# A change to a kernel

A Trainium2 kernel in raw Bass. Each change is traced through the code before it is run; then its result is given, and at the end why.

## The inputs

The reference program's inputs, by name, type and shape:

~~~text
L0_attn_x: float32 [4, 1024, 128]
L0_attn_w_qkv: float32 [128, 384]
L0_attn_b_qkv: float32 [384]
L0_attn_w_out: float32 [128, 128]
L0_attn_b_out: float32 [128]
L0_ffn_gate_w: float32 [16, 128]
L0_ffn_gate_bias: float32 [16]
L0_ffn_Wg: float32 [16, 64, 128]
L0_ffn_Wu: float32 [16, 64, 128]
L0_ffn_Wd: float32 [16, 128, 64]
L0_ffn_Ws_g: float32 [128, 128]
L0_ffn_Ws_u: float32 [128, 128]
L0_ffn_Ws_d: float32 [128, 128]
~~~

## The kernel

This version passes the check below. Parts that the changes do not touch are left out, as marked.

~~~python
from contextlib import ExitStack
import concourse.bass as bass
from concourse import mybir
F32 = mybir.dt.float32
F32R = mybir.dt.float32r
F16 = mybir.dt.float16
BF16 = mybir.dt.bfloat16
ALU = mybir.AluOpType
ACT = mybir.ActivationFunctionType
AX_X = mybir.AxisListType.X
P = 128
B, S, D = 4, 1024, 128
H, HD = 16, 8
HG = H // 4
WINDOW = 32
BLK = 32
NBLK = S // BLK
CH = 512
NCH = S // CH
TPC = CH // P
NT = S // P
BPC = CH // BLK
LOC = CH // (2 * BLK)
E, TOPK, NGRP, TOPG = 16, 4, 4, 2
I = 64
EP = E // 2
NUP = EP + 1
ROUTE_SCALE = 2.5
LN_EPS = 1e-5
Q_SCALE = float(HD) ** -0.5
QTR = 256
ATT, EXP = (0, 1, 2), (3, 4, 5)
ACC, Y = 6, 7
BANKS = 8
LAG_PV = 4
LAG_DOWN = 3
NPROB = 6
NHID = 4
NWT = 3
ROUTE_PARTS = 7
C32 = {"ident": 128, "vmask": HG * BLK, "eye32": BLK, "onerow": 1, "lower": NGRP * NGRP}
CR = {"pairsel": EP * P, "repeat": 4 * P}
C16 = {"q_a": HG * P, "q_b": HG * P, "k_a": HG * P, "k_b": HG * P, "negmax": P}
CBF = {"identb": 128, "win": CH, "win0": CH}
def fields(sizes):
    at, out = 0, {}
    for name, n in sizes.items():
        out[name] = (at, at + n)
        at += n
    return out, at
def global_tiles():
    return [(j, c, max(BLK * j, CH * c), CH * (c + 1) - max(BLK * j, CH * c))
            for j in range(NBLK) for c in range(j // BPC, NCH)]
def global_max_tiles():
    return [(j, c, min(CH, BLK * (j + 1) - CH * c)) for j in range(NBLK) for c in range(j // BPC + 1)]
GT, GM = global_tiles(), global_max_tiles()
SCORES = [len(GT)] + [NBLK // LOC] * (HG - 1)
SCORES_BEFORE = [sum(SCORES[:g]) for g in range(HG + 1)]
MAXES = [len(GM)] + [NBLK // LOC] * (HG - 1)
def cost(s):
    kind = s[0]
    if kind in ("score", "max", "pv") and s[1] == 0:
        cols = (GM if kind == "max" else GT)[s[2]][-1]
        return 60 + cols * (0.9 if kind == "pv" else 0.45)
    return {"up": 1600, "down": 860, "q": 640, "k": 640, "v": 430, "vn": 860, "qsel": 430, "ksel": 430, "qfull": 640,
            "score": 500, "max": 500, "pv": 600, "proj": 860, "outT": 430, "xT": 430, "gate": 860, "cwT": 430}.get(kind, 0)
def merged(a, b):
    at_a, at_b = sum(map(cost, a)) or 1, sum(map(cost, b)) or 1
    out, i, done_a, done_b = [], 0, 0, 0
    for step in a:
        while i < len(b) and (done_b + cost(b[i]) / 2) / at_b <= done_a / at_a:
            done_b += cost(b[i])
            out.append(b[i])
            i += 1
        out.append(step)
        done_a += cost(step)
    return out + b[i:]
def weight_steps():
    return [("weights", kind, lo, min(lo + 4, NUP)) for kind in range(3) for lo in range(0, NUP, 4)]
def prepare_steps(c):
    return [("xT", c), ("q", c), ("k", c), ("vn", c)] + [("v", c, i) for i in range(4)]
def route_steps():
    return [("gate",)] + [("route", i) for i in range(ROUTE_PARTS)]
def heads_ready(g):
    return ([("qsel", g, c) for c in range(NCH)] + [("ksel", g, c) for c in range(NCH)] + [("pads", g)]
            + [("max", g, n) for n in range(MAXES[g])] + [("maxdone", g)])
def attention_steps():
    out = [("qfull", 0, c) for c in range(NCH)]
    for g in range(HG):
        run = []
        for n in range(SCORES[g] + LAG_PV):
            if n < SCORES[g]:
                run.append(("score", g, n))
            if n >= LAG_PV:
                run.append(("pv", g, n - LAG_PV))
        out += merged(run, heads_ready(g + 1) if g + 1 < HG else [])
        out.append(("norm", g))
        if g + 1 < HG:
            out += [("qfull", g + 1, c) for c in range(NCH)]
    return out
def expert_steps(c):
    out = []
    for t in range(NUP + LAG_DOWN):
        if 1 <= t <= NUP:
            out.append(("times", c, t - 1))
        if t < NUP:
            out.append(("up", c, t))
        if t >= LAG_DOWN:
            out.append(("down", c, t - LAG_DOWN))
    return out + [("z", c)]
def batch_steps(more):
    first = [("cwT", c) for c in range(NCH)] + [("hold",)] + expert_steps(0) + [("z2", 0)]
    if more:
        first = merged(first, [("stats",), ("ln", 0), ("ln", 1)])
    out = merged(attention_steps(), first) + [("ctx",)]
    second = expert_steps(1)
    rest = [("z2", 1), ("mul", 1)]
    if not more:
        return out + second[:6] + [("proj", c) for c in range(NCH)] + [("mul", 0)] + second[6:12] + [("outT", 0)] + second[12:] + rest + [("outT", 1)]
    head = second[:3]
    out += head
    ahead = (prepare_steps(0) + [("proj", c) for c in range(NCH)] + [("mul", 0)] + prepare_steps(1) + [("outT", 0)]
             + merged(heads_ready(0), route_steps()))
    behind = second[3:] + [("nothing",)] * 12 + rest + [("nothing",)] * 2
    out += [x for x in merged(ahead, behind) if x[0] != "nothing"] + [("outT", 1)]
    return out
class Section:
    def __init__(self, steps):
        self.steps, self.place = steps, {}
        self.fills, self.empties = [0] * BANKS, [0] * BANKS
        turns = {ATT: 0, EXP: 0}
        for s in steps:
            if s[0] in ("pv", "down") and s[2] == 0:
                self.add(("acc", s[1]) if s[0] == "pv" else ("y", s[1]), ACC if s[0] == "pv" else Y, 0)
            if s[0] in ("pv", "down", "norm", "z", "z2", "ln", "stats", "pads", "maxdone", "hold", "ctx", "route", "times",
                        "mul", "setup"):
                continue
            ring = EXP if s[0] in ("up", "weights") else ATT
            parts = [s] if s[0] != "up" else [s + (x,) for x in ("gate", "weight", "up") if x != "weight" or s[2] < EP]
            for part in parts:
                self.add(part, ring[turns[ring] % len(ring)], 1)
                turns[ring] += 1
    def add(self, tile, bank, signalled):
        self.place[tile] = (bank, self.fills[bank], self.empties[bank])
        self.fills[bank] += signalled
        self.empties[bank] += 1
FIRST = Section([("stats",), ("ln", 0), ("ln", 1), ("setup",), ("small",)] + prepare_steps(0) + prepare_steps(1)
                + merged(heads_ready(0), route_steps() + weight_steps()))
BODY = Section(batch_steps(True))
LAST = Section(batch_steps(False))
class At:
    def __init__(self, section, b):
        self.section, self.b, self.steps = section, b, section.steps
        self.next = 0 if section is FIRST else b + 1
    def bank(self, tile):
        return self.section.place[tile][0]
    def filled(self, tile):
        bank, fills, _ = self.section.place[tile]
        if self.section is FIRST:
            return fills + 1
        return self.b * BODY.fills[bank] + (FIRST.fills[bank] + fills + 1)
    def free(self, tile):
        bank, _, empties = self.section.place[tile]
        if self.section is FIRST:
            return empties + 1
        return self.b * BODY.empties[bank] + (FIRST.empties[bank] + empties + 1)
    def taken(self, tile):
        return self.free(tile) + 1
def build(nc, x, w_qkv, b_qkv, w_out, b_out, gate_w, gate_bias, Wg, Wu, Wd, Ws_g, Ws_u, Ws_d,
          c32, cr, c16, out):
    with ExitStack() as ctx:
        def sb(name, shape, dt=F32):
            return ctx.enter_context(nc.sbuf_tensor(name, shape, dt))
        def sem(name):
            return ctx.enter_context(nc.semaphore(name))
        banks = [ctx.enter_context(nc.psum_tensor(f"bank{i}", [P, CH], F32)) for i in range(BANKS)]
# ... lines 177 to 181 left out
        def const32(name):
            return k32[:, f32at[name][0]:f32at[name][1]]
        def const16(name, g=0):
            return k16[:, f16at[name][0] + g * P:f16at[name][0] + (g + 1) * P]
        def constbf(name):
            return kbf[:, bfat[name][0]:bfat[name][1]]
# ... lines 188 to 219 left out
        xT = sb("xT", [P, S])
        xh = sb("xh", [P, S], F32R)
        xl = sb("xl", [P, S], F32R)
        qkh = sb("qkh", [P, 2, S], F16)
        qkl = sb("qkl", [P, 2, S], F16)
        xT1, xh1, xl1 = sb("xT1", [P, CH]), sb("xh1", [P, CH], F32R), sb("xl1", [P, CH], F32R)
        vbd = sb("vbd", [P, NBLK, HG, 2 * BLK])
        nblk_r = -(-(nfr + nbf) // (HG * 2 * BLK))
        kr = vbd[:, 0:nblk_r].rearrange("p j g c -> p (j g c)")[:, 0:nfr + nbf]
# ... lines 229 to 235 left out
        prob = stage[:].rearrange("p k t m -> p (k t m)")[:, 0:NPROB * CH].rearrange("p (n q) -> p n q", n=NPROB)
        ctxT = sb("ctxT", [P, S])
        denT = sb("denT", [P, S])
        sT = sb("sT", [P, S])
        z = sb("z", [P, S])
        qkf_first = [z, sT]
        qkf_later = [prob[:, NCH * w:NCH * (w + 1), :].rearrange("p n q -> p (n q)") for w in range(2)]
        th = sb("th", [P, NT, E])
        sc = sb("sc", [P, NT, E])
        sfc = sb("sfc", [P, NT, E])
# ... lines 246 to 259 left out
        cwT = sb("cwT", [96, S], F32R)
# ... lines 261 to 265 left out
        emptied = [sem(f"bank{i}_emptied") for i in range(BANKS)]
# ... lines 267 to 279 left out
        lo_ready = sem("lo_ready")
        cw_ready = sem("cw_ready")
        qpad_ready = sem("qpad_ready")
        kpad_ready = sem("kpad_ready")
        max_ready = sem("max_ready")
        maxd_ready = sem("maxd_ready")
        pv_done = sem("pv_done")
        down_done = sem("down_done")
        tz_ready = sem("tz_ready")
        z2_ready = sem("z2_ready")
        ctx_ready = sem("ctx_ready")
        held = sem("held")
        hid_ready = sem("hid_ready")
        tanh_ready = sem("tanh_ready")
        o_ready = sem("o_ready")
        stored = [sem(f"stored{c}") for c in range(NCH)]
        x_v = x.rearrange("b (t p) d -> b p t d", p=P)
        out_v = out.rearrange("b (t p) d -> b p t d", p=P)
        def chunk(c):
            return slice(CH * c, CH * (c + 1))
        def sections(eng, walk):
            walk(At(FIRST, 0))
            with eng.Fori(0, B - 1) as b:
                walk(At(BODY, b))
            walk(At(LAST, B - 1))
        def both_taken(eng, at, kind, g, own=None):
            first, second = at.bank((kind, g, 0)), at.bank((kind, g, 1))
            if first not in (second, own):
                eng.wait_ge(emptied[first], at.taken((kind, g, 0)))
            if second != own:
                eng.wait_ge(emptied[second], at.taken((kind, g, 1)))
# ... lines 311 to 331 left out
            def of_batch(v, b):
                return v[b] if isinstance(b, int) else v[bass.ds(b, 1)].rearrange("a p t d -> p (a t) d")
            def batch(at):
                b = at.b
                if at.section is BODY:
                    sp.wait_ge(xl_ready, NCH * b + NCH)
                    sp.dma_start(xin[:], of_batch(x_v, b + 1)).then_inc(x_loaded, 16)
                for c in range(NCH):
                    sp.wait_ge(stored[c], 16 * b + 16)
                sp.dma_start(xres[:], of_batch(x_v, b)).then_inc(xres_loaded, 16)
                for c in range(NCH):
                    sp.wait_ge(emptied[at.bank(("outT", c))], at.taken(("outT", c)))
                    sp.dma_start(of_batch(out_v, b)[:, TPC * c:TPC * (c + 1), :], xres[:, TPC * c:TPC * (c + 1), :])\
                        .then_inc(stored[c], 16)
# ... lines 346 to 351 left out
        def _(pe):
            def fill(at, tile):
                pe.wait_ge(emptied[at.bank(tile)], at.free(tile))
                return banks[at.bank(tile)]
            def done(at, tile, ins):
                ins.then_inc(filled[at.bank(tile)], 1)
            def parts3(ps, w_hi, w_lo, x_hi, x_lo):
                pe.matmul(ps[:], w_hi, x_hi, start=True, stop=False)
                pe.matmul(ps[:], w_lo, x_hi, start=False, stop=False)
                return pe.matmul(ps[:], w_hi, x_lo, start=False, stop=True)
            def walk(at):
                b, opened = at.b, set()
                for s in at.steps:
# ... lines 365 to 416 left out
                        done(at, s, ins)
                    elif kind == "cwT":
                        c = s[1]
                        pe.wait_ge(cw_ready, b + 1)
                        ps = fill(at, s)
                        for i in range(TPC):
                            ins = pe.transpose(ps[0:E, P * i:P * (i + 1)], cw[:, TPC * c + i, :], ident)
# ... lines 424 to 441 left out
                    elif kind == "max":
                        g, n = s[1], s[2]
                        of = b if g else at.next
                        if n == 0:
                            pe.wait_ge(qpad_ready, of * HG + (g + 1))
                            both_taken(pe, at, "ksel", g, at.bank(s))
                        ps = fill(at, s)
                        if g == 0:
                            j, c, cols = GM[n]
                            last = CH * c + cols == BLK * (j + 1)
                            ins = pe.matmul(ps[:, 0:cols], qpad[:, j, :, :], kall[:, g % 2, CH * c:CH * c + cols],
# ... lines 453 to 467 left out
                    elif kind == "score":
                        g, n = s[1], s[2]
                        if n == 0:
                            both_taken(pe, at, "qfull", g, at.bank(s))
                            pe.wait_ge(kpad_ready, b * HG + (g + 1))
                        ps = fill(at, s)
                        if g == 0:
                            j, c, q0, cols = GT[n]
                            diag = q0 == BLK * j
                            ins = pe.matmul(ps[:, 0:cols], kpad[:, g % 2, j, :, :], qall[:, g % 2, q0:q0 + cols],
# ... lines 478 to 491 left out
                    elif kind == "pv":
# ... lines 493 to 498 left out
                        tile = ("score", g, n)
                        pe.wait_ge(emptied[at.bank(tile)], at.taken(tile))
                        pieces = []
                        if g == 0:
                            j, c, q0, cols = GT[n]
                            spans = [(j, q0, 0, cols)]
                        else:
# ... lines 506 to 512 left out
                                q = to
                        for j, qt, q, col, cols in pieces:
                            r, o = 64 * (qt % 2), QTR * (qt // 2) + q % QTR
                            ins = pe.matmul(acc[r:r + 64, o:o + cols], vbd[:, j, g, :], prob[:, t % NPROB, col:col + cols],
                                            start=r not in opened, stop=False, skip_group_check=True)
                            opened.add(r)
                        ins.then_inc(pv_done, 1)
                    elif kind == "proj":
                        c = s[1]
                        pe.wait_ge(ctx_ready, b * NCH + (c + 1))
                        ps = fill(at, s)
                        done(at, s, pe.matmul(ps[:], wout[:], ctxT[:, chunk(c)], start=True, stop=True))
                    elif kind == "up":
                        c, t = s[1], s[2]
                        x_hi, x_lo = (xh[:, chunk(0)], xl[:, chunk(0)]) if c == 0 else (xh1[:], xl1[:])
                        if c == 1 and t == 0:
                            pe.wait_ge(held, b + 1)
                        gate, up, weight = (s + (x,) for x in ("gate", "up", "weight"))
                        ps = fill(at, gate)
                        done(at, gate, parts3(ps, up_hi[:, 0, t, :], up_lo[:, 0, t, :], x_hi, x_lo))
                        if t < EP:
                            if t == 0:
                                pe.wait_ge(emptied[at.bank(("cwT", c))], at.taken(("cwT", c)))
                            ps = fill(at, weight)
                            done(at, weight, pe.matmul(ps[:], pairsel[:, t, :], cwT[:, chunk(c)], start=True, stop=True))
                        ps = fill(at, up)
                        done(at, up, parts3(ps, up_hi[:, 1, t, :], up_lo[:, 1, t, :], x_hi, x_lo))
                    elif kind == "down":
                        c, t = s[1], s[2]
                        i = NUP * c + t
                        if t == 0:
                            fill(at, ("y", c))
                        if t < EP:
                            pe.wait_ge(hid_ready, b * NCH * EP + (EP * c + t + 1))
                        else:
                            up = ("up", c, t, "up")
                            pe.wait_ge(emptied[at.bank(up)], at.taken(up))
                        pe.matmul(banks[at.bank(("y", c))][:], down_w[:, t, :], hid[:, i % NHID, :],
                                  start=(t == 0), stop=(t == NUP - 1)).then_inc(down_done, 1)
                    elif kind == "outT":
                        c = s[1]
                        pe.wait_ge(o_ready, b * NCH + (c + 1))
                        ps = fill(at, s)
                        for i in range(TPC):
# ... lines 557 to 560 left out
        def _(act):
            def walk(at):
                b = at.b
                for s in at.steps:
                    kind = s[0]
                    if kind == "up":
                        c, t = s[1], s[2]
                        i = NUP * c + t
                        gate, weight = s + ("gate",), s + ("weight",)
                        act.wait_ge(filled[at.bank(gate)], at.filled(gate))
                        if i >= NHID:
                            act.wait_ge(down_done, b * NCH * NUP + (i - NHID + 1))
                        act.activation(hid[:, i % NHID, :], banks[at.bank(gate)][:], ACT.Tanh, scale=0.5).then_inc(tanh_ready, 1)
                        if t < EP:
                            iw = EP * c + t
                            act.wait_ge(filled[at.bank(weight)], at.filled(weight))
                            if iw >= NWT:
                                act.wait_ge(hid_ready, b * NCH * EP + (iw - NWT + 1))
                            act.activation(wrow[:, iw % NWT, :], banks[at.bank(weight)][:], ACT.Copy)\
                                .then_inc(emptied[at.bank(weight)], 1)
                        continue
                    if kind == "z":
                        c = s[1]
                        act.wait_ge(emptied[Y], at.taken(("y", c)))
                        act.activation(tz[:], z[:, chunk(c)], ACT.Tanh, scale=0.5).then_inc(tz_ready, 1)
                        continue
                    if kind == "norm":
                        g = s[1]
                        act.wait_ge(pv_done, b * SCORES_BEFORE[HG] + SCORES_BEFORE[g + 1])
                        for u in range(2):
                            for part, to in enumerate((ctxT, denT)):
                                r = 64 * u + 32 * part
                                ins = act.activation(
                                    to[32 * g:32 * g + 32, :].rearrange("p (v u q) -> p u v q", u=2, q=QTR)[:, u],
                                    banks[ACC][r:r + 32, :].rearrange("p (v q) -> p v q", q=QTR), ACT.Copy)
                        ins.then_inc(emptied[ACC], 1)
                        continue
                    if kind not in ("xT", "q", "k", "gate", "qsel", "ksel", "qfull", "score", "proj"):
                        continue
                    ps, freed = banks[at.bank(s)], emptied[at.bank(s)]
                    act.wait_ge(filled[at.bank(s)], at.filled(s))
                    if kind == "q" and at.section is FIRST and s[1] == 0:
                        act.wait_ge(small_ready, 3)
                    if kind == "xT":
                        act.activation(xT[:, chunk(s[1])], ps[:], ACT.Copy).then_inc(freed, 1)
                    elif kind in ("q", "k"):
                        w, c = "qk".index(kind), s[1]
                        scale, bias = (Q_SCALE, bq[:]) if kind == "q" else (1.0, bias3[:, 1:2])
                        qkf = qkf_first if at.section is FIRST else qkf_later
                        act.activation(qkf[w][:, chunk(c)], ps[:], ACT.Identity, bias=bias, scale=scale)
                        act.activation(qkh[:, w, chunk(c)], ps[:], ACT.Identity, bias=bias, scale=scale).then_inc(freed, 1)
                    elif kind == "gate":
                        act.activation(th[:].rearrange("p t e -> p (t e)"), ps[:, 0:NT * E], ACT.Tanh, scale=0.5)\
                            .then_inc(freed, 1)
                    elif kind == "qsel":
                        act.activation(qtmp[:, chunk(s[2])], ps[:], ACT.Copy).then_inc(freed, 1)
                    elif kind == "ksel":
                        act.activation(kall[:, s[1] % 2, chunk(s[2])], ps[:], ACT.Identity, bias=const32("onerow"))\
                            .then_inc(freed, 1)
                    elif kind == "qfull":
                        act.activation(qall[:, s[1] % 2, chunk(s[2])], ps[:], ACT.Copy).then_inc(freed, 1)
                    elif kind == "score":
                        g, n = s[1], s[2]
                        t = SCORES_BEFORE[g] + n
                        cols = GT[n][3] if g == 0 else CH
                        if t >= NPROB:
                            act.wait_ge(pv_done, b * SCORES_BEFORE[HG] + (t - NPROB + 1))
                        act.activation(prob[:, t % NPROB, 0:cols], ps[:, 0:cols], ACT.Exp).then_inc(freed, 1)
                    elif kind == "proj":
                        act.activation(sT[:, chunk(s[1])], ps[:], ACT.Identity, bias=bs[:], scale=0.5).then_inc(freed, 1)
            sections(act, walk)
        @block.vector
        def _(dve):
            def credits():
                for r in emptied:
                    dve.sem_inc(r, 1)
                for st in stored:
                    dve.sem_inc(st, 16)
                dve.memset(ones_row[:], 1.0).then_inc(small_ready, 1)
# ... lines 640 to 656 left out
            def tt(out_, a, b_, op):
                return dve.tensor_tensor(out_, a, b_, op)
            def ts(out_, a, s1, s2, op0, op1=None):
                return dve.tensor_scalar(out_, a, s1, s2, op0, op1) if op1 else dve.tensor_scalar(out_, a, s1, s2, op0)
            def routing(part):
                def over(a, shape, axis):
                    return a.unsqueeze(axis).broadcast_to(shape)
                NG = [P, NT, NGRP, NGRP]
# ... lines 665 to 743 left out
            def walk(at):
# ... lines 745 to 747 left out
                for s in at.steps:
# ... lines 749 to 782 left out
                        ins.then_inc(qpad_ready, 1)
                    elif kind == "maxdone":
                        g = s[1]
                        if g == 0:
                            dve.drain()
                            tt(mxp[:, 0, BPC:NBLK], mxp[:, 0, BPC:NBLK], mxp[:, 1, BPC:NBLK], ALU.max).then_inc(max_ready, 1)
                        both_taken(dve, at, "ksel", g)
                        for h in range(4):
# ... lines 791 to 795 left out
                    elif kind == "route":
                        if s[1] == 0:
                            dve.wait_ge(emptied[at.bank(("gate",))], at.taken(("gate",)))
                        routing(s[1])
                    elif kind == "hold":
                        for to, of in ((xT1, xT), (xh1, xh)):
                            dve.tensor_copy(to[:], of[:, chunk(1)])
                        dve.tensor_copy(xl1[:], xl[:, chunk(1)]).then_inc(held, 1)
                    elif kind == "ctx":
                        dve.wait_ge(emptied[ACC], at.taken(("acc", HG - 1)))
                        for c in range(NCH):
                            dve.reciprocal(denT[:, chunk(c)], denT[:, chunk(c)]).then_inc(rec_ready, 1)
                    elif kind == "z":
                        c = s[1]
                        dve.wait_ge(down_done, b * NCH * NUP + NUP * (c + 1))
                        tt(z[:, chunk(c)], xT[:, chunk(0)] if c == 0 else xT1[:], banks[Y][:], ALU.add).then_inc(emptied[Y], 1)
                    elif kind == "z2":
                        c = s[1]
                        dve.wait_ge(tz_ready, b * NCH + (c + 1))
                        dve.scalar_tensor_tensor(out=z[:, chunk(c)], in0=tz[:], scalar=1.0, in1=z[:, chunk(c)],
                                                 op0=ALU.add, op1=ALU.mult).then_inc(z2_ready, 1)
                    elif kind == "up":
                        i = NUP * s[1] + s[2]
                        gate = s + ("gate",)
                        dve.wait_ge(tanh_ready, b * NCH * NUP + (i + 1))
                        dve.scalar_tensor_tensor(out=hid[:, i % NHID, :], in0=hid[:, i % NHID, :], scalar=1.0,
                                                 in1=banks[at.bank(gate)][:], op0=ALU.add, op1=ALU.mult)\
                            .then_inc(emptied[at.bank(gate)], 1)
                    elif kind == "times":
                        c, t = s[1], s[2]
                        i = NUP * c + t
                        gate, up = ("up", c, t, "gate"), ("up", c, t, "up")
                        dve.wait_ge(emptied[at.bank(gate)], at.taken(gate))
                        dve.wait_ge(filled[at.bank(up)], at.filled(up))
                        tt(hid[:, i % NHID, :], hid[:, i % NHID, :], banks[at.bank(up)][:], ALU.mult)\
                            .then_inc(emptied[at.bank(up)], 1)
                    elif kind in ("weights", "small", "vn", "v", "cwT", "max", "outT"):
# ... lines 833 to 853 left out
                        elif kind == "v":
                            c, i = s[1], s[2]
                            tt(vbd[:].rearrange("p (t i) g c -> p i t g c", i=4)[:, i, TPC * c:TPC * (c + 1), :, 0:BLK],
                               ps[:].rearrange("p (j g c) -> p j g c", j=4, g=HG),
                               vmask.unsqueeze(1).broadcast_to([P, 4, HG, BLK]), ALU.mult).then_inc(freed, 1)
                        elif kind == "cwT":
                            c = s[1]
                            dve.tensor_copy(cwT[0:E, chunk(c)], ps[0:E, :])
                            dve.drain()
                            tt(cwT[32:32 + E, chunk(c)], ps[0:E, :], cwT[0:E, chunk(c)].bitcast(F32), ALU.subtract).then_inc(freed, 1)
                        elif kind == "max":
                            g, n = s[1], s[2]
                            if g == 0:
                                j, c, cols = GM[n]
                                ins = dve.tensor_reduce(mxp[:, c, j:j + 1], ps[:, 0:cols], AX_X, ALU.max)
                            else:
# ... lines 870 to 879 left out
        def _(pool):
            def walk(at):
# ... lines 882 to 889 left out
                for s in at.steps:
                    kind = s[0]
                    if kind == "stats":
                        pool.wait_ge(var_ready, at.next + 1)
                        pool.tensor_tensor(y0[:], ve[:], half[:], ALU.pow).then_inc(pow_ready, 1)
                    elif kind == "xT":
                        c = s[1]
                        pool.wait_ge(xh_ready, at.next * NCH + (c + 1))
                        pool.tensor_tensor(xl[:, chunk(c)], xT[:, chunk(c)], xh[:, chunk(c)].bitcast(F32), ALU.subtract)\
                            .then_inc(xl_ready, 1)
                    elif kind in ("q", "k"):
                        w, c = "qk".index(kind), s[1]
                        pool.wait_ge(emptied[at.bank(s)], at.taken(s))
                        qkf = qkf_first if at.section is FIRST else qkf_later
                        pool.tensor_tensor(qkl[:, w, chunk(c)], qkf[w][:, chunk(c)], qkh[:, w, chunk(c)], ALU.subtract)\
                            .then_inc(lo_ready, 1)
                    elif kind == "maxdone":
                        g = s[1]
                        if g == 0:
                            pool.wait_ge(max_ready, at.next + 1)
                        else:
                            tile = ("max", g, MAXES[g] - 1)
                            pool.wait_ge(emptied[at.bank(tile)], at.taken(tile))
                        pool.tensor_tensor(maxd[:], mxp[:, 0, :].unsqueeze(2).broadcast_to([P, NBLK, BLK]),
                                           const32("eye32").unsqueeze(1).broadcast_to([P, NBLK, BLK]), ALU.mult)\
# ... lines 915 to 934 left out
_INS = ["L0_attn_x", "L0_attn_w_qkv", "L0_attn_b_qkv", "L0_attn_w_out", "L0_attn_b_out", "L0_ffn_gate_w",
        "L0_ffn_gate_bias", "L0_ffn_Wg", "L0_ffn_Wu", "L0_ffn_Wd", "L0_ffn_Ws_g", "L0_ffn_Ws_u", "L0_ffn_Ws_d"]
_OUTS = [((B, S, D), "float32")]
def constants():
    import numpy as np
    rows, cols = np.arange(P)[:, None], np.arange(P)[None, :]
    head, r = rows // BLK, rows % BLK
    f32 = {
        "ident": rows == cols,
        "vmask": np.tile(head == np.arange(BLK)[None, :] // HD, (1, HG)),
# ... lines 945 to 951 left out
    f32 |= {
        "lower": np.tile((np.arange(NGRP)[None, :] < np.arange(NGRP)[:, None]).reshape(1, -1), (P, 1)),
    }
    feature_head, dim = rows // HD, rows % HD
    def select(g, groups):
        out = np.zeros((P, P), bool)
        for part in groups:
            out |= cols == (feature_head - 4 * g) * BLK + part * HD + dim
        return out & (feature_head // 4 == g)
    f16 = {name: np.concatenate([select(g, groups) for g in range(HG)], 1)
           for name, groups in (("q_a", (0, 2)), ("q_b", (1,)), ("k_a", (0, 1)), ("k_b", (2,)))}
    f16["negmax"] = -1.0 * (cols == head * BLK + 3 * HD)
    c = np.arange(CH)[None, :]
# ... lines 965 to 970 left out
    def packed(parts, sizes, dtype):
        return np.concatenate([np.asarray(parts[n]).astype(dtype) for n in sizes], 1)
    return {"c32": packed(f32, C32, np.float32), "cr": packed(fr | bf, CR | CBF, np.float32),
            "c16": packed(f16, C16, np.float16)}
def kernel(**inputs):
# ... lines 976 to 981 left out
    for name, a in [(n, _np.ascontiguousarray(inputs[n])) for n in _INS] + list(constants().items()):
        arrays[f"in_{name}_dram"] = a
        args.append(nc.dram_tensor(f"in_{name}_dram", a.shape, _mybir.dt.from_np(a.dtype), kind="ExternalInput").ap())
    for i, (shape, dtype) in enumerate(_OUTS):
        dt = _mybir.dt.from_np(_np.dtype(dtype))
        args.append(nc.dram_tensor(f"out_{i}_dram", shape, dt, kind="ExternalOutput").ap())
# ... lines 988 to 992 left out
~~~

## The check

Each version is built for the chip and then run in the instruction-level simulator with its race detector on. The run must end, and the outputs must be finite and agree with the reference within bounds. A version can fail by a data race, a semaphore race, a deadlock, NaN or inf, wrong values, a read of memory that it has not written, or a refusal by the build. The simulator fills memory that was never written with NaN and refuses most reads of bytes that still belong to an earlier tile.

## Change 1, to the kernel above

~~~diff
--- before.py
+++ after.py
@@ -12,6 +12,8 @@
 B, S, D = 4, 1024, 128
 H, HD = 16, 8
 HG = H // 4
+HEADS = (1, 2, 3, 0)
+GLOBAL = HG - 1
 WINDOW = 32
 BLK = 32
 NBLK = S // BLK
@@ -54,16 +56,18 @@
 def global_max_tiles():
     return [(j, c, min(CH, BLK * (j + 1) - CH * c)) for j in range(NBLK) for c in range(j // BPC + 1)]
 GT, GM = global_tiles(), global_max_tiles()
-SCORES = [len(GT)] + [NBLK // LOC] * (HG - 1)
+SCORES = [NBLK // LOC] * (HG - 1) + [len(GT)]
 SCORES_BEFORE = [sum(SCORES[:g]) for g in range(HG + 1)]
-MAXES = [len(GM)] + [NBLK // LOC] * (HG - 1)
+MAXES = [NBLK // LOC] * (HG - 1) + [len(GM)]
 def cost(s):
     kind = s[0]
-    if kind in ("score", "max", "pv") and s[1] == 0:
+    if kind in ("score", "max", "pv") and s[1] == GLOBAL:
         cols = (GM if kind == "max" else GT)[s[2]][-1]
-        return 60 + cols * (0.9 if kind == "pv" else 0.45)
-    return {"up": 1600, "down": 860, "q": 640, "k": 640, "v": 430, "vn": 860, "qsel": 430, "ksel": 430, "qfull": 640,
-            "score": 500, "max": 500, "pv": 600, "proj": 860, "outT": 430, "xT": 430, "gate": 860, "cwT": 430}.get(kind, 0)
+        return 60 + cols * (0.45 if kind == "score" else 0.9)
+    return {"up": 1600, "down": 860, "q": 640, "k": 640, "v": 500, "vn": 860, "qsel": 430, "ksel": 430, "qfull": 640,
+            "score": 500, "max": 600, "pv": 600, "proj": 860, "outT": 430, "xT": 430, "gate": 860, "cwT": 430,
+            "route": 1600, "stats": 2500, "ln": 1500, "pads": 1300, "maxdone": 1500, "ctx": 5200, "norm": 2000,
+            "pause": 1000}.get(kind, 0)
 def merged(a, b):
     at_a, at_b = sum(map(cost, a)) or 1, sum(map(cost, b)) or 1
     out, i, done_a, done_b = [], 0, 0, 0
@@ -77,27 +81,24 @@
     return out + b[i:]
 def weight_steps():
     return [("weights", kind, lo, min(lo + 4, NUP)) for kind in range(3) for lo in range(0, NUP, 4)]
-def prepare_steps(c):
-    return [("xT", c), ("q", c), ("k", c), ("vn", c)] + [("v", c, i) for i in range(4)]
-def route_steps():
-    return [("gate",)] + [("route", i) for i in range(ROUTE_PARTS)]
+def prepare_steps():
+    return ([(kind, c) for c in range(NCH) for kind in ("xT", "q", "k")] + [("gate",)]
+            + merged(heads_ready(0), [("route", i) for i in range(ROUTE_PARTS)]))
+def value_steps():
+    return [step for c in range(NCH) for step in [("vn", c)] + [("v", c, i) for i in range(4)]]
 def heads_ready(g):
     return ([("qsel", g, c) for c in range(NCH)] + [("ksel", g, c) for c in range(NCH)] + [("pads", g)]
             + [("max", g, n) for n in range(MAXES[g])] + [("maxdone", g)])
-def attention_steps():
-    out = [("qfull", 0, c) for c in range(NCH)]
-    for g in range(HG):
-        run = []
-        for n in range(SCORES[g] + LAG_PV):
-            if n < SCORES[g]:
-                run.append(("score", g, n))
-            if n >= LAG_PV:
-                run.append(("pv", g, n - LAG_PV))
-        out += merged(run, heads_ready(g + 1) if g + 1 < HG else [])
-        out.append(("norm", g))
-        if g + 1 < HG:
-            out += [("qfull", g + 1, c) for c in range(NCH)]
-    return out
+def operands(g):
+    return [("qfull", g, c) for c in range(NCH)]
+def run_steps(g):
+    out = []
+    for n in range(SCORES[g] + LAG_PV):
+        if n < SCORES[g]:
+            out.append(("score", g, n))
+        if n >= LAG_PV:
+            out.append(("pv", g, n - LAG_PV))
+    return out + [("norm", g)]
 def expert_steps(c):
     out = []
     for t in range(NUP + LAG_DOWN):
@@ -107,23 +108,20 @@
             out.append(("up", c, t))
         if t >= LAG_DOWN:
             out.append(("down", c, t - LAG_DOWN))
-    return out + [("z", c)]
+    return out
+def gate_steps(c):
+    return [("z", c), ("pause",), ("z2", c)]
+def output_steps():
+    return [("ctx",), ("proj", 0), ("mul", 0), ("proj", 1), ("mul", 1), ("outT", 0), ("outT", 1)]
 def batch_steps(more):
-    first = [("cwT", c) for c in range(NCH)] + [("hold",)] + expert_steps(0) + [("z2", 0)]
+    local = operands(0)
+    for g in range(GLOBAL):
+        local += merged(run_steps(g), heads_ready(g + 1) + operands(g + 1))
+    experts = expert_steps(1) + gate_steps(1)
     if more:
-        first = merged(first, [("stats",), ("ln", 0), ("ln", 1)])
-    out = merged(attention_steps(), first) + [("ctx",)]
-    second = expert_steps(1)
-    rest = [("z2", 1), ("mul", 1)]
-    if not more:
-        return out + second[:6] + [("proj", c) for c in range(NCH)] + [("mul", 0)] + second[6:12] + [("outT", 0)] + second[12:] + rest + [("outT", 1)]
-    head = second[:3]
-    out += head
-    ahead = (prepare_steps(0) + [("proj", c) for c in range(NCH)] + [("mul", 0)] + prepare_steps(1) + [("outT", 0)]
-             + merged(heads_ready(0), route_steps()))
-    behind = second[3:] + [("nothing",)] * 12 + rest + [("nothing",)] * 2
-    out += [x for x in merged(ahead, behind) if x[0] != "nothing"] + [("outT", 1)]
-    return out
+        return (merged(local, experts + [("stats",)]) + merged(run_steps(GLOBAL), [("ln", 0), ("ln", 1)] + prepare_steps())
+                + [("cwT", c) for c in range(NCH)] + merged(output_steps() + value_steps(), expert_steps(0)) + gate_steps(0))
+    return merged(merged(local + run_steps(GLOBAL), experts[:-8]) + output_steps()[:3], experts[-8:]) + output_steps()[3:]
 class Section:
     def __init__(self, steps):
         self.steps, self.place = steps, {}
@@ -133,9 +131,10 @@
             if s[0] in ("pv", "down") and s[2] == 0:
                 self.add(("acc", s[1]) if s[0] == "pv" else ("y", s[1]), ACC if s[0] == "pv" else Y, 0)
             if s[0] in ("pv", "down", "norm", "z", "z2", "ln", "stats", "pads", "maxdone", "hold", "ctx", "route", "times",
-                        "mul", "setup"):
+                        "mul", "setup", "pause"):
                 continue
-            ring = EXP if s[0] in ("up", "weights") else ATT
+            ahead = s[0] in ("qsel", "ksel", "max") and s[1] == 0
+            ring = EXP if s[0] in ("up", "weights", "xT", "q", "k", "gate") or ahead else ATT
             parts = [s] if s[0] != "up" else [s + (x,) for x in ("gate", "weight", "up") if x != "weight" or s[2] < EP]
             for part in parts:
                 self.add(part, ring[turns[ring] % len(ring)], 1)
@@ -144,8 +143,8 @@
         self.place[tile] = (bank, self.fills[bank], self.empties[bank])
         self.fills[bank] += signalled
         self.empties[bank] += 1
-FIRST = Section([("stats",), ("ln", 0), ("ln", 1), ("setup",), ("small",)] + prepare_steps(0) + prepare_steps(1)
-                + merged(heads_ready(0), route_steps() + weight_steps()))
+FIRST = Section([("stats",), ("ln", 0), ("ln", 1), ("setup",), ("small",)] + merged(prepare_steps(), weight_steps())
+                + [("cwT", c) for c in range(NCH)] + merged(value_steps(), expert_steps(0)) + gate_steps(0))
 BODY = Section(batch_steps(True))
 LAST = Section(batch_steps(False))
 class At:
@@ -222,7 +221,6 @@
         xl = sb("xl", [P, S], F32R)
         qkh = sb("qkh", [P, 2, S], F16)
         qkl = sb("qkl", [P, 2, S], F16)
-        xT1, xh1, xl1 = sb("xT1", [P, CH]), sb("xh1", [P, CH], F32R), sb("xl1", [P, CH], F32R)
         vbd = sb("vbd", [P, NBLK, HG, 2 * BLK])
         nblk_r = -(-(nfr + nbf) // (HG * 2 * BLK))
         kr = vbd[:, 0:nblk_r].rearrange("p j g c -> p (j g c)")[:, 0:nfr + nbf]
@@ -237,9 +235,8 @@
         ctxT = sb("ctxT", [P, S])
         denT = sb("denT", [P, S])
         sT = sb("sT", [P, S])
+        qkf = sT[:].rearrange("p (w q) -> p w q", w=2)
         z = sb("z", [P, S])
-        qkf_first = [z, sT]
-        qkf_later = [prob[:, NCH * w:NCH * (w + 1), :].rearrange("p n q -> p (n q)") for w in range(2)]
         th = sb("th", [P, NT, E])
         sc = sb("sc", [P, NT, E])
         sfc = sb("sfc", [P, NT, E])
@@ -288,7 +285,6 @@
         tz_ready = sem("tz_ready")
         z2_ready = sem("z2_ready")
         ctx_ready = sem("ctx_ready")
-        held = sem("held")
         hid_ready = sem("hid_ready")
         tanh_ready = sem("tanh_ready")
         o_ready = sem("o_ready")
@@ -417,7 +413,7 @@
                         done(at, s, ins)
                     elif kind == "cwT":
                         c = s[1]
-                        pe.wait_ge(cw_ready, b + 1)
+                        pe.wait_ge(cw_ready, at.next + 1)
                         ps = fill(at, s)
                         for i in range(TPC):
                             ins = pe.transpose(ps[0:E, P * i:P * (i + 1)], cw[:, TPC * c + i, :], ident)
@@ -446,7 +442,7 @@
                             pe.wait_ge(qpad_ready, of * HG + (g + 1))
                             both_taken(pe, at, "ksel", g, at.bank(s))
                         ps = fill(at, s)
-                        if g == 0:
+                        if g == GLOBAL:
                             j, c, cols = GM[n]
                             last = CH * c + cols == BLK * (j + 1)
                             ins = pe.matmul(ps[:, 0:cols], qpad[:, j, :, :], kall[:, g % 2, CH * c:CH * c + cols],
@@ -471,7 +467,7 @@
                             both_taken(pe, at, "qfull", g, at.bank(s))
                             pe.wait_ge(kpad_ready, b * HG + (g + 1))
                         ps = fill(at, s)
-                        if g == 0:
+                        if g == GLOBAL:
                             j, c, q0, cols = GT[n]
                             diag = q0 == BLK * j
                             ins = pe.matmul(ps[:, 0:cols], kpad[:, g % 2, j, :, :], qall[:, g % 2, q0:q0 + cols],
@@ -499,7 +495,7 @@
                         tile = ("score", g, n)
                         pe.wait_ge(emptied[at.bank(tile)], at.taken(tile))
                         pieces = []
-                        if g == 0:
+                        if g == GLOBAL:
                             j, c, q0, cols = GT[n]
                             spans = [(j, q0, 0, cols)]
                         else:
@@ -513,7 +509,7 @@
                                 q = to
                         for j, qt, q, col, cols in pieces:
                             r, o = 64 * (qt % 2), QTR * (qt // 2) + q % QTR
-                            ins = pe.matmul(acc[r:r + 64, o:o + cols], vbd[:, j, g, :], prob[:, t % NPROB, col:col + cols],
+                            ins = pe.matmul(acc[r:r + 64, o:o + cols], vbd[:, j, HEADS[g], :], prob[:, t % NPROB, col:col + cols],
                                             start=r not in opened, stop=False, skip_group_check=True)
                             opened.add(r)
                         ins.then_inc(pv_done, 1)
@@ -524,26 +520,26 @@
                         done(at, s, pe.matmul(ps[:], wout[:], ctxT[:, chunk(c)], start=True, stop=True))
                     elif kind == "up":
                         c, t = s[1], s[2]
-                        x_hi, x_lo = (xh[:, chunk(0)], xl[:, chunk(0)]) if c == 0 else (xh1[:], xl1[:])
-                        if c == 1 and t == 0:
-                            pe.wait_ge(held, b + 1)
+                        x_hi, x_lo = xh[:, chunk(c)], xl[:, chunk(c)]
                         gate, up, weight = (s + (x,) for x in ("gate", "up", "weight"))
                         ps = fill(at, gate)
                         done(at, gate, parts3(ps, up_hi[:, 0, t, :], up_lo[:, 0, t, :], x_hi, x_lo))
                         if t < EP:
-                            if t == 0:
-                                pe.wait_ge(emptied[at.bank(("cwT", c))], at.taken(("cwT", c)))
+                            if c == 0 and t == 0:
+                                for i in range(NCH):
+                                    pe.wait_ge(emptied[at.bank(("cwT", i))], at.taken(("cwT", i)))
                             ps = fill(at, weight)
                             done(at, weight, pe.matmul(ps[:], pairsel[:, t, :], cwT[:, chunk(c)], start=True, stop=True))
                         ps = fill(at, up)
                         done(at, up, parts3(ps, up_hi[:, 1, t, :], up_lo[:, 1, t, :], x_hi, x_lo))
                     elif kind == "down":
                         c, t = s[1], s[2]
+                        of = b if c else at.next
                         i = NUP * c + t
                         if t == 0:
                             fill(at, ("y", c))
                         if t < EP:
-                            pe.wait_ge(hid_ready, b * NCH * EP + (EP * c + t + 1))
+                            pe.wait_ge(hid_ready, of * NCH * EP + (EP * c + t + 1))
                         else:
                             up = ("up", c, t, "up")
                             pe.wait_ge(emptied[at.bank(up)], at.taken(up))
@@ -566,16 +562,17 @@
                     if kind == "up":
                         c, t = s[1], s[2]
                         i = NUP * c + t
+                        of = b if c else at.next
                         gate, weight = s + ("gate",), s + ("weight",)
                         act.wait_ge(filled[at.bank(gate)], at.filled(gate))
                         if i >= NHID:
-                            act.wait_ge(down_done, b * NCH * NUP + (i - NHID + 1))
+                            act.wait_ge(down_done, of * NCH * NUP + (i - NHID + 1))
                         act.activation(hid[:, i % NHID, :], banks[at.bank(gate)][:], ACT.Tanh, scale=0.5).then_inc(tanh_ready, 1)
                         if t < EP:
                             iw = EP * c + t
                             act.wait_ge(filled[at.bank(weight)], at.filled(weight))
                             if iw >= NWT:
-                                act.wait_ge(hid_ready, b * NCH * EP + (iw - NWT + 1))
+                                act.wait_ge(hid_ready, of * NCH * EP + (iw - NWT + 1))
                             act.activation(wrow[:, iw % NWT, :], banks[at.bank(weight)][:], ACT.Copy)\
                                 .then_inc(emptied[at.bank(weight)], 1)
                         continue
@@ -591,7 +588,7 @@
                             for part, to in enumerate((ctxT, denT)):
                                 r = 64 * u + 32 * part
                                 ins = act.activation(
-                                    to[32 * g:32 * g + 32, :].rearrange("p (v u q) -> p u v q", u=2, q=QTR)[:, u],
+                                    to[32 * HEADS[g]:32 * HEADS[g] + 32, :].rearrange("p (v u q) -> p u v q", u=2, q=QTR)[:, u],
                                     banks[ACC][r:r + 32, :].rearrange("p (v q) -> p v q", q=QTR), ACT.Copy)
                         ins.then_inc(emptied[ACC], 1)
                         continue
@@ -606,8 +603,9 @@
                     elif kind in ("q", "k"):
                         w, c = "qk".index(kind), s[1]
                         scale, bias = (Q_SCALE, bq[:]) if kind == "q" else (1.0, bias3[:, 1:2])
-                        qkf = qkf_first if at.section is FIRST else qkf_later
-                        act.activation(qkf[w][:, chunk(c)], ps[:], ACT.Identity, bias=bias, scale=scale)
+                        if c:
+                            act.wait_ge(lo_ready, at.next * 2 * NCH + (2 * c + w - 1))
+                        act.activation(qkf[:, w, :], ps[:], ACT.Identity, bias=bias, scale=scale)
                         act.activation(qkh[:, w, chunk(c)], ps[:], ACT.Identity, bias=bias, scale=scale).then_inc(freed, 1)
                     elif kind == "gate":
                         act.activation(th[:].rearrange("p t e -> p (t e)"), ps[:, 0:NT * E], ACT.Tanh, scale=0.5)\
@@ -622,7 +620,7 @@
                     elif kind == "score":
                         g, n = s[1], s[2]
                         t = SCORES_BEFORE[g] + n
-                        cols = GT[n][3] if g == 0 else CH
+                        cols = GT[n][3] if g == GLOBAL else CH
                         if t >= NPROB:
                             act.wait_ge(pv_done, b * SCORES_BEFORE[HG] + (t - NPROB + 1))
                         act.activation(prob[:, t % NPROB, 0:cols], ps[:, 0:cols], ACT.Exp).then_inc(freed, 1)
@@ -783,7 +781,7 @@
                         ins.then_inc(qpad_ready, 1)
                     elif kind == "maxdone":
                         g = s[1]
-                        if g == 0:
+                        if g == GLOBAL:
                             dve.drain()
                             tt(mxp[:, 0, BPC:NBLK], mxp[:, 0, BPC:NBLK], mxp[:, 1, BPC:NBLK], ALU.max).then_inc(max_ready, 1)
                         both_taken(dve, at, "ksel", g)
@@ -797,27 +795,24 @@
                         if s[1] == 0:
                             dve.wait_ge(emptied[at.bank(("gate",))], at.taken(("gate",)))
                         routing(s[1])
-                    elif kind == "hold":
-                        for to, of in ((xT1, xT), (xh1, xh)):
-                            dve.tensor_copy(to[:], of[:, chunk(1)])
-                        dve.tensor_copy(xl1[:], xl[:, chunk(1)]).then_inc(held, 1)
                     elif kind == "ctx":
                         dve.wait_ge(emptied[ACC], at.taken(("acc", HG - 1)))
                         for c in range(NCH):
                             dve.reciprocal(denT[:, chunk(c)], denT[:, chunk(c)]).then_inc(rec_ready, 1)
                     elif kind == "z":
                         c = s[1]
-                        dve.wait_ge(down_done, b * NCH * NUP + NUP * (c + 1))
-                        tt(z[:, chunk(c)], xT[:, chunk(0)] if c == 0 else xT1[:], banks[Y][:], ALU.add).then_inc(emptied[Y], 1)
+                        of = b if c else at.next
+                        dve.wait_ge(down_done, of * NCH * NUP + NUP * (c + 1))
+                        tt(z[:, chunk(c)], xT[:, chunk(c)], banks[Y][:], ALU.add).then_inc(emptied[Y], 1)
                     elif kind == "z2":
                         c = s[1]
-                        dve.wait_ge(tz_ready, b * NCH + (c + 1))
+                        dve.wait_ge(tz_ready, (b if c else at.next) * NCH + (c + 1))
                         dve.scalar_tensor_tensor(out=z[:, chunk(c)], in0=tz[:], scalar=1.0, in1=z[:, chunk(c)],
                                                  op0=ALU.add, op1=ALU.mult).then_inc(z2_ready, 1)
                     elif kind == "up":
                         i = NUP * s[1] + s[2]
                         gate = s + ("gate",)
-                        dve.wait_ge(tanh_ready, b * NCH * NUP + (i + 1))
+                        dve.wait_ge(tanh_ready, (b if s[1] else at.next) * NCH * NUP + (i + 1))
                         dve.scalar_tensor_tensor(out=hid[:, i % NHID, :], in0=hid[:, i % NHID, :], scalar=1.0,
                                                  in1=banks[at.bank(gate)][:], op0=ALU.add, op1=ALU.mult)\
                             .then_inc(emptied[at.bank(gate)], 1)
@@ -863,7 +858,7 @@
                             tt(cwT[32:32 + E, chunk(c)], ps[0:E, :], cwT[0:E, chunk(c)].bitcast(F32), ALU.subtract).then_inc(freed, 1)
                         elif kind == "max":
                             g, n = s[1], s[2]
-                            if g == 0:
+                            if g == GLOBAL:
                                 j, c, cols = GM[n]
                                 ins = dve.tensor_reduce(mxp[:, c, j:j + 1], ps[:, 0:cols], AX_X, ALU.max)
                             else:
@@ -900,13 +895,12 @@
                     elif kind in ("q", "k"):
                         w, c = "qk".index(kind), s[1]
                         pool.wait_ge(emptied[at.bank(s)], at.taken(s))
-                        qkf = qkf_first if at.section is FIRST else qkf_later
-                        pool.tensor_tensor(qkl[:, w, chunk(c)], qkf[w][:, chunk(c)], qkh[:, w, chunk(c)], ALU.subtract)\
+                        pool.tensor_tensor(qkl[:, w, chunk(c)], qkf[:, w, :], qkh[:, w, chunk(c)], ALU.subtract)\
                             .then_inc(lo_ready, 1)
                     elif kind == "maxdone":
                         g = s[1]
-                        if g == 0:
-                            pool.wait_ge(max_ready, at.next + 1)
+                        if g == GLOBAL:
+                            pool.wait_ge(max_ready, b + 1)
                         else:
                             tile = ("max", g, MAXES[g] - 1)
                             pool.wait_ge(emptied[at.bank(tile)], at.taken(tile))
@@ -958,7 +952,7 @@
         for part in groups:
             out |= cols == (feature_head - 4 * g) * BLK + part * HD + dim
         return out & (feature_head // 4 == g)
-    f16 = {name: np.concatenate([select(g, groups) for g in range(HG)], 1)
+    f16 = {name: np.concatenate([select(g, groups) for g in HEADS], 1)
            for name, groups in (("q_a", (0, 2)), ("q_b", (1,)), ("k_a", (0, 1)), ("k_b", (2,)))}
     f16["negmax"] = -1.0 * (cols == head * BLK + 3 * HD)
     c = np.arange(CH)[None, :]
~~~

### Trace

1. Hunks in diff order.
 - `HEADS`, `GLOBAL`: the full-causal head group moves from index 0 to index 3. `SCORES`, `MAXES` and `cost` follow.
 - Step builders: values move out of `prepare_steps`. Expert chunk 0 of the next batch and its `z`/`z2` move to the end of FIRST and BODY. LAST keeps only chunk 1.
 - `Section`: `xT`, `q`, `k`, `gate` and group 0's `qsel`/`ksel`/`max` move to banks 3-5. A `pause` kind is added.
 - Buffers: `xT1`, `xh1`, `xl1`, `held`, `qkf_first`, `qkf_later` go. `qkf` becomes a view of `sT`, two halves of 512.
 - PE: `cw_ready` uses `at.next`, `HEADS[g]` indexes `vbd`, `up` reads `xh`/`xl` directly and waits for both `cwT` chunks, `down` counts with `of`.
 - ACT: `of` counts, `HEADS` in `norm`, a `lo_ready` wait in `q`/`k`.
 - DVE: `GLOBAL`, no `hold`, `of` counts. Pool: `qkf`, `max_ready` at `b + 1`. Constants: selections listed in `HEADS` order.

2. Head permutation. `const16(name, g)` takes slot g, now holding `select(HEADS[g], ...)`. Slot 3 holds group 0. `pv` reads `vbd[:, j, HEADS[g], :]` and `norm` writes rows `32 * HEADS[g]`, so starts are 32, 64, 96, 0. The three uses agree, and `GT`/`GM` are used at g = 3 in cost, score, max, pv, ACT and DVE.

3. Does `weight_steps()` at cost zero break FIRST? In `merged(prepare_steps(), weight_steps())`, `at_b` is 1 and `0 <= 0` holds at once, so all 9 weight tiles come before `("xT", 0)`. DVE handles them before routing. PE waits `cw_ready >= 1` before `cwT`, and experts follow. The waits of the weight loads themselves are left out.

4. Expert counts. FIRST has `next` = 0: `down_done` goes to 9. BODY 0, c = 1, t = 0: i = 9, ACT waits `0 + 9 - 4 + 1 = 6`, the down of i = 5, the previous user of hid slot 1. Later c = 0 of BODY 0 has `of` = 1, base 18, matching 9 + 9. For LAST, b = 3: base 54, and at entry the count is 9 + 3*18 = 63, i.e. 54 + 9. `tanh_ready` runs the same way; `hid_ready` has base 16 and 8 per chunk.

5. For c = 0, i < 4 there is no hid wait, and slots 0 and 1 were last used by i = 16, 17. ACT's earlier `("z", 1)` waits `emptied[Y]` at `taken(("y", 1))`; DVE increments that after all downs. That wait also covers `wrow` for iw < 3, since the downs need `hid_ready`.

6. Bank Y. FIRST adds one `y`, BODY two (y1, y0). `free` in FIRST is 1, met by the credit; BODY 0: y1 needs 2, y0 needs 3; LAST y1 needs 3*2+1+1 = 8. Seven tiles plus the credit supply it.

7. `xT`/`xh`/`xl` without copies. Chunk 1 is read by `up(1, t)` and `z(1)`, all in `experts` of the first merge; the new `xT` steps sit in the second. PE's transposes follow the `up` matmuls, and the Trainium skill's tensor page says MATMULs complete in program order. ACT writes `xT` only after its own `z` wait on `emptied[Y]`, hence after DVE's read. `xh` and `xl` come downstream of that transpose. The removed `held` wait has nothing left to guard.

8. `cwT`. BODY's new `cwT` transposes come after `up(1, ...)` on PE, so the DVE write cannot meet those reads. `up(0, 0)` waits both chunks, and chunk 1 is then still intact for the next section. LAST has no c = 0, so the missing `cwT` places are never looked up.

9. `qkf` over `sT`. Pool raises `lo_ready` in order q0, k0, q1, k1. ACT at c = 1 waits `4*next + 1` for q and `+ 2` for k, exactly the reader of the half. At c = 0, could the previous batch's `mul` still read `sT`? `outT` waits `o_ready` on PE before the next section's q matmuls. Is `proj`'s write ordered after Pool's last read? Group 0's `qsel` consumes `qkl` before `proj` on PE, though its own wait is left out.

10. Does `pv` see the new `vbd`? Values now follow `maxdone(0)`, so `kpad_ready` no longer implies them. BODY opens with `qfull(0,0)`, `qfull(0,1)`, `score(0,0)` on banks 0, 1, 2; each `fill` waits for every earlier tile of its bank emptied, including all `v` tiles. Four scores precede the first `pv`. The other direction: `value_steps` follow the last `pv` on PE.

11. Double slots. Next group 0 uses `kall`/`kpad` slot 0 while global g = 3 reads slot 1; g = 2's readers precede on PE. `operands(g + 1)` fills the other slot of `qall`. `qfull(3)` comes before the prepare steps, so `qkh` is not overwritten early. `max(g + 1)` follows `qfull(g)`, which guards `mxp` and `maxd` through `maxd_ready`, whose wait is left out. `max_ready` counts one per batch section: `b + 1`.

12. Ring mixing. Prepare tiles and `up` tiles share banks 3-5, but never interleave: experts end with `times(8)` before prepare begins. `both_taken` may skip `own`, since the later tile's `free` covers the skipped `taken`. Every wait points to an earlier or the same step in the one list, so no cycle shows.

13. `z` chunk 0 for the next batch versus `mul(0)`. Costs: output and values total 13500, experts 22140; the last down's threshold is 0.98, above 13000/13500 = 0.963 before the last `v`. So it follows both `outT` on PE. DVE's `z` waits it, thus after `o_ready`.

14. `mul(1)` now precedes `outT(0)`; formerly it followed. Would a one-chunk result buffer be overwritten? The destination of `mul` and the source of `outT` are in left-out lines, so this stays unproven either way.

15. `prob` slots 0-5 of a new batch: ACT's `norm(3)` has waited for all `pv_done`. `pause` is skipped by `Section`, by ACT's list and by the printed chains. LAST's `experts[-8:]` starts at `down(1, 5)`, and order is kept. SBUF only shrinks.

16. Forecast: no printed line yields a fault. The riskiest new access is the `pv` read of `vbd` after the values moved behind group 0's pads; `fill` on banks 0, 1 and 2 closes it. The residue is the unseen `mul`/`outT` buffer and other left-out waits. A pass is expected.

Verdict before the run: it passes the check (chance of passing: 72 in 100).

### Result

The version deadlocked.

~~~text
DeadlockException: Deadlock detected!
simulate(): machine quiescent with 47 timeline(s) still parked — deadlock:
  core 0 I-120: parked on SemWait { wait: SyncWait { sync_type: semaphore, id: 108, ant_name: Some("bank0_emptied"), wait_mode: sem_ge_imm, wait_value: Some(206), wait_reg: None }, receive_overhead_ns: 0 }
  core 0 I-2126: parked on SemWait { wait: SyncWait { sync_type: semaphore, id: 140, ant_name: Some("hid_ready"), wait_mode: sem_ge_imm, wait_value: Some(62), wait_reg: None }, receive_overhead_ns: 29 }
  core 0 I-3789: parked on SemWait { wait: SyncWait { sync_type: semaphore, id: 135, ant_name: Some("pv_done"), wait_mode: sem_ge_imm, wait_value: Some(184), wait_reg: None }, receive_overhead_ns: 8 }
[cut]
~~~

## Trying a fix

The message is cut. Its `hid_ready` value 62 is 3*16 + 14: the PE wait of `("down", 1, 5)` in LAST. `pv_done` 184 is 3*60 + 4, which fits ACT's wait in `("norm", 0)`. So PE stands at down 5 while the first group's attention is unfinished. In `batch_steps`, the new LAST return merges `experts[-8:]` with the whole list before it. `merged` puts down 5 at 430/4440, about 0.10 of that list, before `up(1, 5)` and `times(1, 5)`, which must supply its hidden tile. PE, in program order, never reaches them. The tail must follow every step of `experts[:-8]` and overlap only `output_steps()[:3]`. Moving the bracket does that; no wait count is wrong. The return for `more` merges no split expert list.

~~~diff
--- before.py
+++ after.py
@@ -122,5 +122,5 @@
         return (merged(local, experts + [("stats",)]) + merged(run_steps(GLOBAL), [("ln", 0), ("ln", 1)] + prepare_steps())
                 + [("cwT", c) for c in range(NCH)] + merged(output_steps() + value_steps(), expert_steps(0)) + gate_steps(0))
-    return merged(merged(local + run_steps(GLOBAL), experts[:-8]) + output_steps()[:3], experts[-8:]) + output_steps()[3:]
+    return merged(local + run_steps(GLOBAL), experts[:-8]) + merged(output_steps()[:3], experts[-8:]) + output_steps()[3:]
 class Section:
     def __init__(self, steps):
~~~

Every up and times step up to `times(1, 7)` and `up(1, 8)` now precedes down 5, so each hidden tile has its producer earlier in the list. The merged tail keeps `z2(1)` before `mul(0)` and `mul(1)`, and `ctx` still precedes `proj(0)`. The section's tiles and signal totals stay the same. FIRST and BODY were already passed by the run. The remaining risk is a left-out wait or buffer of `mul` and `outT` in LAST. A pass is likely. Chance of passing: 88 in 100.

The patched version passed the check.

The run confirms that no other deadlock, race or wrong value was behind the ordering fault in the simulator; it settles nothing about a chip. The patch cures the fault and keeps the overlap of the expert tail with `ctx` and `proj(0)`. The forecast's "FIRST and BODY were already passed by the run" is an inference from the counts at the stall. The `bank0_emptied` wait for 206 fits the same stall: `taken(("outT", 0))` in LAST is 3*51 + 5 + 46 + 2 = 206, SP's wait before it stores the last batch's first chunk, which PE cannot reach. The line that raises `hid_ready` is left out. That it cannot fire for `down(1, 5)` follows from the printed PE order, since `up(1, 5)` comes later.

## Why change 1 failed

`merged(a, b)` keeps the order inside `a` and inside `b`, not between them. Before the change LAST also cut the experts, into `second[:6]`, `second[6:12]` and `second[12:]`, but joined the pieces with `+`, which kept each `up` ahead of its `down`. A chip would be expected to hang too (not run): the Trainium skill's page on debugging hangs names unsatisfiable semaphore waits as a cause.

The trace in hindsight. Step 15 went wrong: "LAST's `experts[-8:]` starts at `down(1, 5)`, and order is kept." The slice was counted correctly, but the order was assumed. The line `(done_b + cost(b[i]) / 2) / at_b <= done_a / at_a` would have shown the fault: step 13 applied that same rule to BODY.

Step 12's "Every wait points to an earlier or the same step in the one list, so no cycle shows" is false for LAST: `down(1, 5)` waits on a later step, and `times(1, 8)` is also placed early, at 860/4440 or about 19%. Step 4's counts hold as numbers but presume each `up` before its `down`. Step 16's "no printed line yields a fault" falls with steps 12 and 15, since `merged`, the slices and the `hid_ready` wait are all printed.

Step 14's doubt about `mul` and `outT` did not show as a fault in the run of the patched version, which still has `mul(1)` before `outT(0)`.

To carry over. When a schedule built by a cost-based merge is sliced and the pieces are merged again at different nesting levels, work out where the first step of the later piece lands against its producers in the earlier piece. Order inside each argument says nothing about order between the two.
